# A change to a kernel

A Trainium2 kernel in raw Bass. Each change is traced through the code before it is run; then its result is given, and at the end why.

## The reference

~~~python
import numpy as np
import jax
import jax.numpy as jnp
def _softmax(x, axis=-1):
    return jax.nn.softmax(x, axis=axis)
def _gelu(x):
    return jax.nn.gelu(x, approximate=True)
def _silu(x):
    return jax.nn.silu(x)
def _sigmoid(x):
    return jax.nn.sigmoid(x)
def _layernorm(x, axis=-1, eps=1e-05):
    m = jnp.mean(x, axis=axis, keepdims=True)
    v = jnp.var(x, axis=axis, keepdims=True)
    return (x - m) / jnp.sqrt(v + eps)
def _scatter_add(tgt, idx, src, axis=0):
    return tgt.at[idx].add(src)
def _segment_sum(src, seg, n):
    return jax.ops.segment_sum(src, seg, n)
kernel_name = 'mk_gnn_preln_d2_gnn_r32_623a99'
def setup_inputs(seed: int=0):
    np.random.seed(seed)
    _w = jnp.asarray
    def _rec_inputs():
        import jax
        import jax.numpy as jnp
        _gk = jax.random.key(seed)
        x = -0.000202 + 1 * jax.random.normal(jax.random.fold_in(_gk, 1), (3125, 64), jnp.float32)
        _s = jax.random.randint(jax.random.fold_in(_gk, 2), (50000,), 0, 3125, jnp.int32)
        _d = jax.random.randint(jax.random.fold_in(_gk, 3), (50000,), 0, 3125, jnp.int32)
        _loop = jnp.arange(3125, dtype=jnp.int32)
        src = jnp.concatenate([_s, _d, _loop])
        dst = jnp.concatenate([_d, _s, _loop])
        _o = jnp.argsort(dst, stable=True)
        src = src[_o]
        dst = dst[_o]
        edge_attr_64 = -8.16379e-05 + 0.999858 * jax.random.normal(jax.random.fold_in(_gk, 12), (103125, 64), jnp.float32)
        edge_weight = jax.random.uniform(jax.random.fold_in(_gk, 13), (103125,), jnp.float32, 0.0, 0.0625)
        return (x, src, dst, edge_attr_64, edge_weight)
    x, src, dst, edge_attr_64, edge_weight = _rec_inputs()
    def _L0_gnn_setup():
        import jax, jax.numpy as jnp
        import numpy as np
        N = 3125
        E = 50000
        DN = 64
        DE = 64
        def _w(k, shape):
            fan_in = shape[0]
            return jax.random.normal(k, shape, dtype=jnp.float32) / np.sqrt(fan_in)
        key = jax.random.key(seed)
        ks = jax.random.split(key, 12)
        x = jax.random.normal(ks[0], (N, DN), dtype=jnp.float32)
        e = jax.random.normal(ks[1], (E, DE), dtype=jnp.float32)
        senders = jax.random.randint(ks[2], (E,), 0, N)
        receivers = jax.random.randint(ks[3], (E,), 0, N)
        return {'x': x, 'e': e, 'senders': senders, 'receivers': receivers, 'We1': _w(ks[4], (DE + 2 * DN, DE)), 'be1': jnp.zeros((DE,), jnp.float32), 'We2': _w(ks[5], (DE, DE)), 'be2': jnp.zeros((DE,), jnp.float32), 'We3': _w(ks[6], (DE, DE)), 'be3': jnp.zeros((DE,), jnp.float32), 'Wn1': _w(ks[7], (DN + DE, DN)), 'bn1': jnp.zeros((DN,), jnp.float32), 'Wn2': _w(ks[8], (DN, DN)), 'bn2': jnp.zeros((DN,), jnp.float32), 'Wn3': _w(ks[9], (DN, DN)), 'bn3': jnp.zeros((DN,), jnp.float32)}
    _L0_gnn_all = _L0_gnn_setup()
    _L0_gnn_in = {k: v for k, v in _L0_gnn_all.items() if k in ('We1', 'be1', 'We2', 'be2', 'We3', 'be3', 'Wn1', 'bn1', 'Wn2', 'bn2', 'Wn3', 'bn3')}
    del _L0_gnn_all
    def _L1_gnn_setup():
        import jax, jax.numpy as jnp
        import numpy as np
        V = 3125
        C = 64
        D = 64
        W = 8
        DEG = 16
        E = V * DEG
        key = jax.random.key(seed)
        k = jax.random.split(key, 6)
        data = jax.random.normal(k[0], (V, C), dtype=jnp.float32)
        edge_src = jnp.repeat(jnp.arange(V, dtype=jnp.int32), DEG)
        edge_dst = jax.random.randint(k[1], (E,), 0, V, dtype=jnp.int32)
        edge_vals = jnp.full((E,), 1.0 / DEG, dtype=jnp.float32)
        var_u = 0.1 * jax.random.normal(k[2], (C, W), dtype=jnp.float32)
        var_c = 0.1 * jax.random.normal(k[3], (W,), dtype=jnp.float32)
        var_w = 0.1 * jax.random.normal(k[4], (W, C, D), dtype=jnp.float32)
        var_b = 0.1 * jax.random.normal(k[5], (D,), dtype=jnp.float32)
        return {'data': data, 'edge_src': edge_src, 'edge_dst': edge_dst, 'edge_vals': edge_vals, 'var_u': var_u, 'var_c': var_c, 'var_w': var_w, 'var_b': var_b}
    _L1_gnn_all = _L1_gnn_setup()
    _L1_gnn_in = {k: v for k, v in _L1_gnn_all.items() if k in ('var_u', 'var_c', 'var_w', 'var_b')}
    del _L1_gnn_all
    return {'x': x, 'src': src, 'dst': dst, 'edge_attr_64': edge_attr_64, 'edge_weight': edge_weight, 'L0_gnn_We1': _L0_gnn_in['We1'], 'L0_gnn_be1': _L0_gnn_in['be1'], 'L0_gnn_We2': _L0_gnn_in['We2'], 'L0_gnn_be2': _L0_gnn_in['be2'], 'L0_gnn_We3': _L0_gnn_in['We3'], 'L0_gnn_be3': _L0_gnn_in['be3'], 'L0_gnn_Wn1': _L0_gnn_in['Wn1'], 'L0_gnn_bn1': _L0_gnn_in['bn1'], 'L0_gnn_Wn2': _L0_gnn_in['Wn2'], 'L0_gnn_bn2': _L0_gnn_in['bn2'], 'L0_gnn_Wn3': _L0_gnn_in['Wn3'], 'L0_gnn_bn3': _L0_gnn_in['bn3'], 'L1_gnn_var_u': _L1_gnn_in['var_u'], 'L1_gnn_var_c': _L1_gnn_in['var_c'], 'L1_gnn_var_w': _L1_gnn_in['var_w'], 'L1_gnn_var_b': _L1_gnn_in['var_b']}
def reference(x, src, dst, edge_attr_64, edge_weight, L0_gnn_We1, L0_gnn_be1, L0_gnn_We2, L0_gnn_be2, L0_gnn_We3, L0_gnn_be3, L0_gnn_Wn1, L0_gnn_bn1, L0_gnn_Wn2, L0_gnn_bn2, L0_gnn_Wn3, L0_gnn_bn3, L1_gnn_var_u, L1_gnn_var_c, L1_gnn_var_w, L1_gnn_var_b):
    import jax
    import jax.numpy as jnp
    def _L0_gnn_ref(x, e, senders, receivers, We1, be1, We2, be2, We3, be3, Wn1, bn1, Wn2, bn2, Wn3, bn3):
        import jax, jax.numpy as jnp
        import numpy as np
        N = 3125
        E = 50000
        DN = 64
        DE = 64
        def _w(k, shape):
            fan_in = shape[0]
            return jax.random.normal(k, shape, dtype=jnp.float32) / np.sqrt(fan_in)
        h = jnp.concatenate([e, x[senders], x[receivers]], axis=-1)
        h = jax.nn.relu(h @ We1 + be1)
        h = jax.nn.relu(h @ We2 + be2)
        e_new = h @ We3 + be3
        agg = jax.ops.segment_sum(e_new, receivers, num_segments=N)
        g = jnp.concatenate([x, agg], axis=-1)
        g = jax.nn.relu(g @ Wn1 + bn1)
        g = jax.nn.relu(g @ Wn2 + bn2)
        x_new = g @ Wn3 + bn3
        return x_new
    def _L1_gnn_ref(data, edge_src, edge_dst, edge_vals, var_u, var_c, var_w, var_b):
        import jax, jax.numpy as jnp
        import numpy as np
        V = 3125
        C = 64
        D = 64
        W = 8
        DEG = 16
        E = V * DEG
        num_v = data.shape[0]
        x_u = data @ var_u
        x_v = data @ -var_u
        logits = x_u[edge_src] + x_v[edge_dst] + var_c
        q = jax.nn.softmax(logits, axis=-1)
        x_sep = data[edge_dst] * edge_vals[:, None]
        y = jnp.zeros((num_v, var_w.shape[-1]), dtype=data.dtype)
        for m in range(var_c.shape[0]):
            agg = jax.ops.segment_sum(q[:, m:m + 1] * x_sep, edge_src, num_segments=num_v)
            y = y + agg @ var_w[m]
        return y + var_b
    h = jnp.maximum(_layernorm(x, axis=-1), 0.0)
    x = x + _L0_gnn_ref(h, edge_attr_64, src, dst, L0_gnn_We1, L0_gnn_be1, L0_gnn_We2, L0_gnn_be2, L0_gnn_We3, L0_gnn_be3, L0_gnn_Wn1, L0_gnn_bn1, L0_gnn_Wn2, L0_gnn_bn2, L0_gnn_Wn3, L0_gnn_bn3)
    h = jnp.maximum(_layernorm(x, axis=-1), 0.0)
    x = x + _L1_gnn_ref(h, src, dst, edge_weight, L1_gnn_var_u, L1_gnn_var_c, L1_gnn_var_w, L1_gnn_var_b)
    return x
_drawn_inputs = setup_inputs
def setup_inputs(seed=0):
    import zlib
    import numpy as np
    out = dict(_drawn_inputs(seed))
    spreads = {'L0_gnn_be1': (0.0, 0.1),
     'L0_gnn_be2': (0.0, 0.1),
     'L0_gnn_be3': (0.0, 0.1),
     'L0_gnn_bn1': (0.0, 0.683),
     'L0_gnn_bn2': (0.0, 0.678),
     'L0_gnn_bn3': (0.0, 0.378)}
    factors = {'edge_weight': 8.0, 'L1_gnn_var_u': 8.0, 'L1_gnn_var_c': 8.0, 'L1_gnn_var_b': 2.732}
    for name, (base, spread) in spreads.items():
        noise = np.random.default_rng([zlib.crc32(name.encode()), seed]).standard_normal(out[name].shape)
        drawn = base * np.exp(spread * noise) if base else spread * noise
        out[name] = jnp.asarray(drawn.astype(out[name].dtype))
    for name, factor in factors.items():
        out[name] = (out[name] * factor).astype(out[name].dtype)
    return out
~~~

## The kernel

This version passes the check below. Parts that the changes do not touch are left out, as marked.

~~~python
from contextlib import ExitStack
import concourse.bass as bass
from concourse import mybir
F32 = mybir.dt.float32
I32 = mybir.dt.int32
BF16 = mybir.dt.bfloat16
I16 = mybir.dt.int16
ALU = mybir.AluOpType
ACT = mybir.ActivationFunctionType
AX_X = mybir.AxisListType.X
N = 3125
E = 103125
D = 64
M = 8
P = 125
NB = N // P
NT = E // P
TG = 3
NG = NT // TG
GE = TG * P
PAIRS = NG // 2
TRASH = N
ROWS = N + P
IC = 75
NIC = NT // IC
DC = D + 1
ZC = M * D
RB = 4
TURNS = NG // RB
WG = 64
WT = 16
CB = 4
NCH = -(-NB // CB)
CW = CB * P
EPS = 1e-5
ROUND = 1.5 * 2.0 ** 23
ZBACK = 3
PARTS = 3
TW = 256
def chunk_blocks(c):
    return range(c * CB, min(NB, c * CB + CB))
def chunk_cols(c):
    return c * CW, min(N, c * CW + CW)
def build_gnn(nc, a, out):
    tA = nc.dram_tensor("table_src", (N, D), F32, kind="Internal").ap()
    tB = nc.dram_tensor("table_dst", (N, D), F32, kind="Internal").ap()
    tU = nc.dram_tensor("table_logit_src", (N, M), F32, kind="Internal").ap()
    tV = nc.dram_tensor("table_logit_dst", (N, M), F32, kind="Internal").ap()
    tZ = nc.dram_tensor("table_value_dst", (N * M, D), F32, kind="Internal").ap()
    tV3 = nc.dram_tensor("table_logit_dst_parts", (N, PARTS * M), BF16, kind="Internal").ap()
    tK = nc.dram_tensor("sources_and_mod_p", (NT, 2, P), I16, kind="Internal").ap()
    tD = nc.dram_tensor("receivers", (E,), I16, kind="Internal").ap()
    tZrow = tZ.rearrange("(n m) f -> n (m f)", m=M)
    sum0 = [nc.dram_tensor(f"sum0_{q}", (ROWS, DC), F32, kind="Internal").ap() for q in range(TG)]
    sum1 = [nc.dram_tensor(f"sum1_{q}", (ROWS, D), F32, kind="Internal").ap() for q in range(TG)]
    with ExitStack() as ctx:
        def sb(name, shape, dt=F32):
            return ctx.enter_context(nc.sbuf_tensor(name, shape, dt))
        def sem(name):
            return ctx.enter_context(nc.semaphore(name))
        pair = [ctx.enter_context(nc.psum_tensor(f"banks{k}", [128, 1024], F32)) for k in range(4)]
# ... lines 62 to 71 left out
        wn2 = sb("wn2", [DC, D])
        wn3 = sb("wn3", [DC, D])
        w_z = sb("w_z", [D, M, D])
        w_u = sb("w_u", [DC, 2 * M])
        vb = sb("vb", [P, D])
        eps_col = sb("eps_col", [P, 1])
        ones = sb("ones", [1, P])
        iota_g = sb("iota_g", [P, WG])
        part = sb("part", [P, 1])
        src_i = sb("src_i", [P, NT + RB * TG], I32)
        dst_i = sb("dst_i", [P, NT + RB * TG], I32)
        src_f = sb("src_f", [P, NT])
        dst_f = sb("dst_f", [P, NT])
        wgt = sb("wgt", [P, NT])
# ... lines 86 to 113 left out
        X = sb("X", [128, RB, TG, 2 * D])
        Y = sb("Y", [P, 2, TG, D])
        XT = sb("XT", [128, RB, GE])
        H1 = sb("H1", [DC, RB, GE])
        H2 = sb("H2", [P, RB, TG, DC])
        KB = sb("KB", [P, RB, GE], I32)
        S = sb("S", [P, RB, TG, P])
        SL = sb("SL", [P, 2, TG, P])
        dd = sb("dd", [P, 4, TG])
        C = sb("C", [P, 2, TG, DC])
# ... lines 124 to 127 left out
        U = sb("U", [P, RB, TG, M])
        V = sb("V", [P, 2, TG, M])
        Z = sb("Z", [P, 2, TG, ZC])
        zero = Z[:].rearrange("p j q f -> p (j q f)")[:, 0:(NB + 1) * DC].rearrange("p (b f) -> p b f", f=DC)
        KBT = sb("KBT", [WG, RB, GE], I32)
        OT = sb("OT", [WG, RB, GE])
        BW = sb("BW", [WG, RB, D])
        VW = sb("VW", [WG, RB, PARTS, M], BF16)
        L = sb("L", [P, RB, TG, M])
        EX = sb("EX", [P, RB, TG, M])
        r4 = sb("r4", [P, 4, TG])
        r8 = sb("r8", [P, TG, NB])
        abf = ab[:].rearrange("p b f -> p (b f)")
        K2 = KB[:].rearrange("p j e -> p (j e)").bitcast(I16).rearrange("p (j q k e) -> p j q k e", q=TG, k=2, e=P)
        KBT2 = KBT[:].rearrange("n j e -> n (j e)").bitcast(I16)[:, 0:RB * GE].rearrange("n (j e) -> n j e", j=RB)
        TM = abf[:, RB * GE // 2:RB * GE // 2 + TG * NB * M].rearrange("p (q h m) -> p q h m", q=TG, m=M)
# ... lines 144 to 156 left out
        OLT = H2[:].rearrange("p j q f -> p (j q f)")[:, 0:RB * GE // 2].bitcast(BF16).rearrange(
            "p (j e) -> p j e", j=RB)
        HM = r8[:]
        flat = Z[:].rearrange("p j q f -> p (j q f)")
        at_oe, at_oh, at_end = RB * TG * WT * M, RB * TG * (WT * M + WG), RB * TG * (WT * M + WG + WT)
        Q = flat[:, 0:at_oe].rearrange("p (j q n m) -> p j q n m", j=RB, q=TG, m=M)
        OE = flat[:, at_oe:at_oh].rearrange("p (j q n) -> p j q n", j=RB, q=TG)
        OH = flat[:, at_oh:at_end].rearrange("p (j q n) -> p j q n", j=RB, q=TG)
        ZW = X[:, :, :, 0:D]
        R = XT
# ... lines 167 to 195 left out
        kb_load = [[sem(f"kb_load{l}_{j}") for j in range(RB)] for l in range(2)]
        bw_load = [sem(f"bw_load{j}") for j in range(RB)]
        zw_load = [sem(f"zw_load{j}") for j in range(RB)]
        f_T, f_XT, f_OT, f_h1, f_H1, f_h2, f_H2, f_OE, f_seg, f_acc, f_dd, f_chain, f_SL, f_cnt = (
            sem(f"f_{n}") for n in ("T", "XT", "OT", "h1", "H1", "h2", "H2", "OE", "seg", "acc", "dd", "chain", "SL", "cnt"))
        k_out = sem("k_out")
        v3_out = sem("v3_out")
        u_HM, u_log, u_max, u_sum, u_rec, u_scale, u_head, u_OH = (
            sem(f"u_{n}") for n in ("HM", "log", "max", "sum", "rec", "scale", "head", "OH"))
        u_OLT, u_cand, u_TM, u_sel = sem("u_OLT"), sem("u_cand"), sem("u_TM"), sem("u_sel")
        u_OT, u_V, u_S, u_L, u_EX, u_Q, u_R, u_RS, u_C, u_CS = (
            sem(f"u_{n}") for n in ("OT", "V", "S", "L", "EX", "Q", "R", "RS", "C", "CS"))
        slots_ready = [sem(f"slots_ready{l}") for l in range(2)]
        dve_g = [sem(f"dve_group{l}") for l in range(2)]
        act_g = [sem(f"act_group{l}") for l in range(2)]
        pe_g = [sem(f"pe_group{l}") for l in range(2)]
        D0_S, D0_SL, D0_CNT, D0_ONE, D0_OFF, D0_MUL, D0_IDX, D0_SUM, D0_C, DVE0 = *range(1, 10), 9
        A0_XT, A0_H1, A0_H2, ACT0 = 1, 2, 3, 3
# ... lines 214 to 219 left out
            def __init__(self):
                self.n, self.at = 0, {}
            def add(self, *names):
                for name in names:
                    self.n += 1
                    self.at[name] = self.n
# ... lines 226 to 264 left out
        def done_dve(eng, name):
            eng.wait_ge(dve_step, dv.at[name])
        def done_act(eng, name):
            eng.wait_ge(act_step, ac.at[name])
        def done_pe(eng, name):
            eng.wait_ge(pe_step, pe_.at[name])
        DEPTH = 6
        def over_groups(eng, body):
            for s in range(2 * RB):
                body(s // RB, s % RB)
            with eng.Fori(2, TURNS) as t:
                for j in range(RB):
                    body(t, j)
            for s in range(TURNS * RB, NG + DEPTH):
                body(s // RB, s % RB)
        def back(step, t, j, k):
            jk = (j - k) % RB
            tk = t + (j - k - jk) // RB
            if not isinstance(t, int) or 0 <= RB * tk + jk < NG:
                step(tk, jk)
        def done(eng, counter, t, j, k=0):
            g = RB * t + j - k
            if not isinstance(t, int) or g >= 0:
                eng.wait_ge(counter, g + 1)
        def load_flag(eng):
            eng.wait_ge(flag_ready, 1)
            return eng.value_load(flag_i[0:1, 0:1], min_val=0, max_val=1)
        edge_in = a["edge_attr_64"]
        nodes = "(b p) f -> p b f"
        WIN_SPAN = 21
        WL = 19
        block = ctx.enter_context(nc.Block())
        @block.sync
        def _(sp):
# ... lines 299 to 332 left out
            with sp.If(flag_):
                def rows0w(t, j):
# ... lines 335 to 344 left out
                    first = sp.value_load(first_of[0:1, bass.ds(g, 1), 0], min_val=0, max_val=N - WG)
                    sp.dma_start(BW[:, j, :], tB[bass.ds(first, WG), :]).then_inc(bw_load[j], 16)
                sp.wait_ge(table_out, 32)
                over_groups(sp, lambda t, j: back(rows0w, t, j, 0))
            with sp.Else():
                def rows0(i, j):
                    g = 2 * i + j
                    sp.wait_ge(pe_g[0], g * PE0 + P0_T)
                    sp.wait_ge(dve_g[0], g * DVE0 + D0_S)
                    sp.dma_start(X[0:P, j, :, 0:D], edge_in[bass.ds(g * GE, GE), :].rearrange("(q p) f -> p q f", p=P)
                                 ).then_inc(rows_in[0][j], 16)
                    sp.dma_start(KB[:, j, :], a["dst"][bass.ds(g * GE, GE)].partition_broadcast(P)
                                 ).then_inc(rows_in[0][j], 16)
# ... lines 358 to 366 left out
                done_dve(sp, ("u", b))
                sp.dma_start(tZrow[b * P:(b + 1) * P, :], zrow[:, b % 2, :]).then_inc(z_out[b % 2], 16)
            sp.dma_start(tU.rearrange(nodes, p=P), urow[:]).then_inc(table_out, 16)
            sp.dma_start(tV.rearrange(nodes, p=P), vrow[:]).then_inc(table_out, 16)
            done_dve(sp, "v3")
            sp.dma_start(tV3.rearrange(nodes, p=P), v_parts.rearrange("p b k m -> p b (k m)")).then_inc(v3_out, 16)
            flag_ = load_flag(sp)
            with sp.If(flag_):
                regs = [sp.alloc_register(f"first{k}") for k in range(1 + TG)]
                def rows1w(t, j, first):
                    done(sp, u_V, t, j, RB)
                    sp.sem_inc(sp_go, 1)
                    sp.dma_start(VW[:, j].rearrange("n k m -> n (k m)"), tV3[bass.ds(first, WG), :]
                                 ).then_inc(bw_load[j], 16)
                def rows1z(t, j, firsts):
                    done(sp, u_C, t, j, RB)
                    sp.sem_inc(sp_go, 1)
                    for q in range(TG):
                        sp.dma_start(ZW[:, j, q, :], tZ[bass.ds(firsts[q] * M, WT * M), :]).then_inc(zw_load[j], 16)
                sp.wait_ge(table_out, 64)
                sp.wait_ge(v3_out, 16)
                sp.wait_ge(z_out[0], 16 * (NB - NB // 2))
                sp.wait_ge(z_out[1], 16 * (NB // 2))
                def body1w(t, j):
                    if isinstance(t, int) and RB * t + j >= NG + ZBACK:
                        return
                    sp.load(regs, first_of[0:1, bass.ds(RB * t + j, 1), :])
                    firsts = ([sp.snap(regs[0], min_val=0, max_val=N - WG)]
                              + [sp.snap(r, min_val=0, max_val=N - WT) for r in regs[1:]])
                    back(lambda t, j: rows1w(t, j, firsts[0]), t, j, 0)
                    back(lambda t, j: rows1z(t, j, firsts[1:]), t, j, ZBACK)
                over_groups(sp, body1w)
            with sp.Else():
                def rows1(i, j):
                    g = 2 * i + j
                    sp.wait_ge(dve_g[1], g * DVE1 + D1_S)
                    sp.dma_start(KB[:, j, :], a["src"][bass.ds(g * GE, GE)].partition_broadcast(P)
                                 ).then_inc(rows_in[1][j], 16)
# ... lines 405 to 435 left out
            def gathers0w(t, j):
                done(pool, slots_ready[0], t, j)
                pool.sem_inc(pool_go, 1)
                for q in range(TG):
                    pool.indirect_dma_start(X[0:P, j, q, D:2 * D], None, tA,
                                            bass.IndirectOffsetOnAxis(ap=slot_s[:, j, q:q + 1], axis=0)
                                            ).then_inc(gat_a[0][j][q], 16)
            def scatters1w(t, j):
                done(pool, u_CS, t, j)
                for q in range(TG):
                    pool.wait_ge(scat[1][q], 16 * (RB * t + j))
                    pool.sem_inc(retired[1], 1)
                    pool.indirect_dma_start(sum1[q], bass.IndirectOffsetOnAxis(ap=slot_c[:, j, q:q + 1], axis=0),
                                            C1[:, j, q, :], None, compute_op=ALU.add).then_inc(scat[1][q], 16)
            def body1w(t, j):
                back(scatters1w, t, j, 5)
# ... lines 452 to 468 left out
            def scatters(l, i, j):
                g = 2 * i + j
                for q in range(TG):
                    pool.wait_ge(scat[l][q], 16 * g)
                    pool.sem_inc(retired[l], 1)
                pool.wait_ge(dve_g[l], g * (DVE0, DVE1)[l] + (D0_C, D1_C)[l] + 2 * (DVE0, DVE1)[l])
                pool.sem_inc(pool_go, 1)
                for q in range(TG):
                    pool.indirect_dma_start((sum0, sum1)[l][q],
                                            bass.IndirectOffsetOnAxis(ap=slot_c[:, j, q:q + 1], axis=0),
                                            (C, C1)[l][:, j, q, :], None, compute_op=ALU.add
                                            ).then_inc(scat[l][q], 16)
# ... lines 481 to 503 left out
        def _(act):
            def norm_std(name, var):
                done_dve(act, var)
                act.activation(st[:, 2], st[:, 1], ACT.Sqrt, bias=eps_col[:, 0:1], scale=1.0 / D).then_inc(act_step, 1)
            def slots(l, i, j):
                g = 2 * i + j
                act.copy(slot_s[:, j, :], src_i[:, bass.ds(g * TG, TG)])
                act.copy(slot_d[:, j, :], dst_i[:, bass.ds(g * TG, TG)]).then_inc(slots_ready[l], 1)
            norm_std("std", "var")
            for c in range(NCH):
# ... lines 514 to 516 left out
            def group0(i, j):
                g = 2 * i + j
                act.wait_ge(pe_g[0], (g + 2) * PE0 + P0_T)
                act.copy(XT[:, j, :], bank[j % 2][:, 0:GE]).then_inc(act_g[0], 1)
                slots(0, i + 1, j)
                act.wait_ge(pe_g[0], (g + 2) * PE0 + P0_H1)
                act.activation(H1[0:D, j, :], bank[2 + j % 2][0:D, 0:GE], ACT.Relu).then_inc(act_g[0], 1)
                act.wait_ge(pe_g[0], (g + 2) * PE0 + P0_H2)
                act.activation(H2[:, j, :, 0:D], bank[4 + j % 2][0:P, 0:TG * D].rearrange("p (q f) -> p q f", q=TG),
                               ACT.Relu).then_inc(act_g[0], 1)
            done_dve(act, "padd")
            done_dve(act, ("turned_f", 5))
            act.sem_inc(act_g[0], 2 * ACT0)
            act.sem_inc(act_g[1], 2 * ACT1)
            def slots_w(l, t, j):
                act.copy(slot_s[:, j, :], src_i[:, bass.ds((RB * t + j) * TG, TG)]).then_inc(slots_ready[l], 1)
            def turned_w(t, j):
                done(act, f_T, t, j)
                done(act, f_h1, t, j, RB)
                act.copy(XT[:, j, :], bank[j % 2][:, 0:GE]).then_inc(f_XT, 1)
                slots_w(0, t + 1, j)
            def hidden1_w(t, j):
                done(act, f_h1, t, j)
                done(act, f_h2, t, j, RB)
                act.activation(H1[0:D, j, :], bank[2 + j % 2][0:D, 0:GE], ACT.Relu).then_inc(f_H1, 1)
            def hidden2_w(t, j):
                done(act, f_h2, t, j)
                done(act, f_seg, t, j, RB)
                act.activation(H2[:, j, :, 0:D], bank[4 + j % 2][0:P, 0:TG * D].rearrange("p (q f) -> p q f", q=TG),
                               ACT.Relu).then_inc(f_H2, 1)
            def sources0_w(t, j):
                done(act, f_SL, t, j, RB)
                act.dma_start(KB[:, j, :], a["src"][bass.ds((RB * t + j) * GE, GE)].partition_broadcast(P)
                              ).then_inc(kb_load[0][j], 16)
            def body0w(t, j):
                back(sources0_w, t, j, -2)
                back(turned_w, t, j, 0)
                back(hidden1_w, t, j, 1)
                back(hidden2_w, t, j, 2)
# ... lines 556 to 575 left out
            for s, to in (("g1", hT), ("g2", nT2)):
                for c in range(NCH):
                    lo, hi = chunk_cols(c)
                    done_pe(act, (s, c))
                    act.activation(to[0:D, lo:hi], bank[c % 2][0:D, 0:hi - lo], ACT.Relu).then_inc(act_step, 1)
            norm_std("std'", "var'")
            for c in range(NCH):
# ... lines 583 to 585 left out
            def group1(i, j):
                g = 2 * i + j
                act.wait_ge(dve_g[1], (g + 2) * DVE1 + D1_SUB)
                act.activation(EX[:, j], L[:, j], ACT.Exp).then_inc(act_g[1], 1)
                act.wait_ge(pe_g[1], (g + 2) * PE1 + P1_C)
                slots(1, i + 1, j)
            def exps_w(t, j):
                done(act, u_L, t, j)
                done(act, u_Q, t, j, RB)
                act.activation(EX[:, j], L[:, j], ACT.Exp).then_inc(u_EX, 1)
            def reduced_w(t, j):
                done(act, u_R, t, j)
                done(act, u_C, t, j, RB)
                act.copy(R[:, j, :], bank[2 + j % 2][:, 0:GE]).then_inc(u_RS, 1)
            def combined_w(t, j):
                g = RB * t + j
                done(act, u_C, t, j)
                act.wait_ge(retired[1], TG * g)
                act.copy(slot_c[:, j, :], slot_all[:, bass.ds(g * TG, TG)])
                act.copy(C1[:, j], bank[5][0:P, 0:TG * D].rearrange("p (q f) -> p q f", q=TG)).then_inc(u_CS, 1)
            def rows1_w(t, j):
                at = bass.ds((RB * t + j) * GE, GE)
                done(act, u_OT, t, j, RB)
                act.dma_start(KBT2[:, j, :], tD[at].partition_broadcast(WG)).then_inc(kbt_load[1][j], 16)
                done(act, u_S, t, j, RB)
                done(act, u_OLT, t, j, RB)
                act.dma_start(K2[:, j].rearrange("p q k e -> p (q k e)"),
                              tK[bass.ds((RB * t + j) * TG, TG)].rearrange("t k p -> (t k p)").partition_broadcast(P)
                              ).then_inc(kb_load[1][j], 16)
            def body1w(t, j):
                back(rows1_w, t, j, -2)
                back(reduced_w, t, j, 4)
                back(combined_w, t, j, 5)
                back(exps_w, t, j, 1)
            flag_ = load_flag(act)
            with act.If(flag_):
                act.wait_ge(f_dd, 1)
                act.wait_ge(k_out, 48)
                rows1_w(0, 0)
                rows1_w(0, 1)
# ... lines 626 to 634 left out
        def _(dve):
            def step(ins):
                ins.then_inc(dve_step, 1)
            windows = [0]
            def win(ins):
                windows[0] += 1
                ins.then_inc(win_dve, 1)
                dve.wait_ge(win_dve, windows[0])
# ... lines 643 to 652 left out
                step(dve.reciprocal(st[:, 3], st[:, 2]))
                done_dve(dve, "rstd" + t)
                step(dve.tensor_tensor(h[:], h[:], st[:, 3].unsqueeze(2).to_broadcast([P, NB, D]), ALU.mult))
                done_dve(dve, "norm" + t)
                step(dve.tensor_scalar(h[:], h[:], 0.0, None, ALU.max))
            dve.memset(eps_col[:], EPS)
            win(dve.memset(ones[:], 1.0))
            win(dve.memset(sT[:], 0.0))
            dve.wait_ge(idx_in, 48)
            step(dve.tensor_copy(raw[:, 0:2], rawi))
            def blocks_of(to, from_, names):
                step(dve.tensor_scalar(to, from_, 1.0 / P, -(P - 1) / 2.0 / P, ALU.mult, ALU.add))
                done_dve(dve, names[0])
                step(dve.tensor_scalar(to, to, ROUND, None, ALU.add))
                done_dve(dve, names[1])
                step(dve.tensor_scalar(to, to, -ROUND, None, ALU.add))
                done_dve(dve, names[2])
# ... lines 670 to 737 left out
            def equal_rows(l, i, j, keys):
# ... lines 739 to 743 left out
                dve.tensor_tensor(S[:, j], KB[:, j, :].rearrange("p (q f) -> p q f", q=TG),
                                  kf.unsqueeze(2).to_broadcast([P, TG, P]), ALU.is_equal).then_inc(s, 1)
                dve.wait_ge(s, base + D0_S)
                dve.tensor_tensor(SL[:, 0], S[:, j], tri[:].unsqueeze(1).to_broadcast([P, TG, P]),
# ... lines 748 to 751 left out
                dve.tensor_scalar(dd[:, 1], dd[:, 0], 1.0, None, ALU.min).then_inc(s, 1)
                dve.tensor_scalar(dd[:, 2], kf, -1.0, trash[:, 0:1], ALU.mult, ALU.add).then_inc(s, 1)
                dve.wait_ge(s, base + D0_OFF)
                dve.tensor_tensor(dd[:, 3], dd[:, 1], dd[:, 2], ALU.mult).then_inc(s, 1)
                dve.wait_ge(s, base + D0_MUL)
                dve.wait_ge(retired[l], TG * g)
                dve.tensor_tensor(slot_c[:, j, :], dd[:, 3], kf, ALU.add).then_inc(s, 1)
            def group0(i, j):
                g = 2 * i + j
                base = (g + 2) * DVE0
                equal_rows(0, i, j, dst_f)
                for q in range(TG):
                    dve.wait_ge(gat_a[0][j][q], (i + 1) * 16)
                    dve.wait_ge(gat_b[0][j][q], (i + 1) * 16)
                dve.tensor_tensor(X[0:P, j, :, D:2 * D], X[0:P, j, :, D:2 * D], Y[:, j], ALU.add).then_inc(dve_g[0], 1)
                dve.wait_ge(pe_g[0], (g + 2) * PE0 + P0_C)
                dve.tensor_copy(C[:, j], bank[6 + j % 2][0:P, 0:TG * DC].rearrange("p (q f) -> p q f", q=TG)
                                ).then_inc(dve_g[0], 1)
            def window_t(t, j):
                dve.wait_ge(kbt_load[0][j], (t + 1) * 16)
                done(dve, f_h1, t, j, RB)
                dve.tensor_scalar(OT[:, j, :], KBT[:, j, :], base_p[0:WG, bass.ds(RB * t + j, 1)], None,
                                  ALU.is_equal).then_inc(f_OT, 1)
            def window_e(t, j):
                done(dve, f_seg, t, j, RB)
                dve.tensor_tensor(OE[:, j], iota_g[:].unsqueeze(1).to_broadcast([P, TG, WG]),
                                  rel_g[:, bass.ds((RB * t + j) * TG, TG)].unsqueeze(2).to_broadcast([P, TG, WG]),
                                  ALU.is_equal).then_inc(f_OE, 1)
            def add_window(t, j):
                done(dve, f_seg, t, j)
                done(dve, f_acc, t, j, 1)
                first = dve.value_load(first_of[0:1, bass.ds(RB * t + j, 1), 0], min_val=0, max_val=N - WG)
                to = sT[:, bass.ds(first, WG)]
                dve.tensor_tensor(to, to, bank[6 + j % 2][0:DC, 0:WG], ALU.add).then_inc(f_acc, 1)
            def same_before(t, j):
                g = RB * t + j
                dve.wait_ge(kb_load[0][j], (t + 1) * 16)
                done(dve, f_cnt, t, j, 2)
                for q in range(TG):
                    last = dve.scalar_tensor_tensor(out=SL[:, j % 2, q, :], in0=KB[:, j, q * P:(q + 1) * P],
                                                    scalar=src_f[:, bass.ds(g * TG + q, 1)], in1=tri[:],
                                                    op0=ALU.is_equal, op1=ALU.mult)
                last.then_inc(f_SL, 1)
            def count_before(t, j):
                g = RB * t + j
                done(dve, f_SL, t, j)
                dve.tensor_reduce(counts[:, bass.ds(g * TG, TG)], SL[:, j % 2], AX_X, ALU.add).then_inc(f_cnt, 1)
            def body0w(t, j):
                back(window_t, t, j, 0)
                back(same_before, t, j, 1)
                back(window_e, t, j, 2)
                back(count_before, t, j, 1)
                back(add_window, t, j, 3)
            flag_ = load_flag(dve)
            with dve.If(flag_):
# ... lines 807 to 810 left out
                dve.tensor_scalar(counts[:], counts[:], 1.0, None, ALU.min).then_inc(f_chain, 1)
                dve.tensor_scalar(base[:], src_f[:], -1.0, trash[:, 0:1], ALU.mult, ALU.add).then_inc(f_chain, 1)
                dve.wait_ge(f_chain, 2)
                dve.tensor_tensor(base[:], base[:], counts[:], ALU.mult).then_inc(f_chain, 1)
                dve.wait_ge(f_chain, 3)
                dve.tensor_tensor(slot_all[:], base[:], src_f[:], ALU.add).then_inc(f_dd, 1)
            with dve.Else():
                with dve.Fori(0, PAIRS) as i:
# ... lines 819 to 843 left out
            def group1(i, j):
# ... lines 845 to 852 left out
                dve.wait_ge(s, base + D1_LOG)
                dve.tensor_reduce(r4[:, 0], L[:, j], AX_X, ALU.max).then_inc(s, 1)
                dve.wait_ge(s, base + D1_MAX)
                dve.tensor_tensor(L[:, j], L[:, j], r4[:, 0].unsqueeze(2).to_broadcast([P, TG, M]),
                                  ALU.subtract).then_inc(s, 1)
                dve.wait_ge(act_g[1], (g + 2) * ACT1 + A1_EXP)
                dve.tensor_reduce(r4[:, 1], EX[:, j], AX_X, ALU.add).then_inc(s, 1)
                dve.wait_ge(s, base + D1_SUM)
                dve.reciprocal(r4[:, 2], r4[:, 1]).then_inc(s, 1)
                dve.wait_ge(s, base + D1_REC)
                dve.tensor_tensor(r4[:, 3], r4[:, 2], wgt[:, bass.ds(g * TG, TG)], ALU.mult).then_inc(s, 1)
                dve.wait_ge(s, base + D1_QS)
                dve.tensor_tensor(EX[:, j], EX[:, j], r4[:, 3].unsqueeze(2).to_broadcast([P, TG, M]),
# ... lines 866 to 896 left out
            def window1_t(t, j):
                dve.wait_ge(kbt_load[1][j], (t + 1) * 16)
                done(dve, u_V, t, j, RB)
                dve.tensor_scalar(OT1[:, j, :], KBT2[:, j, :], base_p[0:WG, bass.ds(RB * t + j, 1)], None,
                                  ALU.is_equal).then_inc(u_OT, 1)
            def sources_t(t, j):
                dve.wait_ge(kb_load[1][j], (t + 1) * 16)
                done(dve, u_cand, t, j, RB)
                dve.tensor_scalar(OLT[:, j, :].rearrange("p (q e) -> p q e", q=TG), K2[:, j, :, 1, :], part[:, 0:1], None, ALU.is_equal).then_inc(u_OLT, 1)
            def block_mask(t, j):
                done(dve, u_TM, t, j, 1)
                dve.tensor_tensor(HM, iota_g[:, 0:NB].unsqueeze(1).to_broadcast([P, TG, NB]),
                                  src_hi[:, bass.ds((RB * t + j) * TG, TG)].unsqueeze(2).to_broadcast([P, TG, NB]),
                                  ALU.is_equal).then_inc(u_HM, 1)
            def choose(t, j):
                done(dve, u_HM, t, j)
                done(dve, u_cand, t, j)
                done(dve, u_sel, t, j, 1)
                cand = pair[3 * (j % 2)][0:P, 0:TG * TW].rearrange("p (q n) -> p q n", q=TG)[:, :, 0:NB * M]
                dve.tensor_tensor(TM, cand.rearrange("p q (h m) -> p q h m", m=M),
                                  HM.unsqueeze(3).to_broadcast([P, TG, NB, M]), ALU.mult).then_inc(u_TM, 1)
            def source_logits(t, j):
                done(dve, u_TM, t, j)
                dve.tensor_reduce(U[:, j], TM.rearrange("p q h m -> p q m h"), AX_X, ALU.add).then_inc(u_sel, 1)
            def same_source(t, j):
                kf = src_f[:, bass.ds((RB * t + j) * TG, TG)]
                dve.wait_ge(kb_load[1][j], (t + 1) * 16)
                done(dve, u_R, t, j, RB)
                dve.tensor_tensor(S[:, j], K2[:, j, :, 0, :],
                                  kf.unsqueeze(2).to_broadcast([P, TG, P]), ALU.is_equal).then_inc(u_S, 1)
            def logits(t, j):
                done(dve, u_sel, t, j)
                done(dve, u_V, t, j)
                done(dve, u_EX, t, j, RB)
                dve.tensor_tensor(L[:, j], U[:, j], bank[4][0:P, 0:TG * M].rearrange(
                    "p (q m) -> p q m", q=TG), ALU.add).then_inc(u_log, 1)
            def logits_max(t, j):
                done(dve, u_log, t, j)
                dve.tensor_reduce(r4[:, 0], L[:, j], AX_X, ALU.max).then_inc(u_max, 1)
            def logits_less_max(t, j):
                done(dve, u_max, t, j)
                dve.tensor_tensor(L[:, j], L[:, j], r4[:, 0].unsqueeze(2).to_broadcast([P, TG, M]),
                                  ALU.subtract).then_inc(u_L, 1)
            def exp_sums(t, j):
                done(dve, u_EX, t, j)
                dve.tensor_reduce(r4[:, 1], EX[:, j], AX_X, ALU.add).then_inc(u_sum, 1)
            def edge_weights(t, j):
                done(dve, u_sum, t, j)
                dve.reciprocal(r4[:, 2], r4[:, 1]).then_inc(u_rec, 1)
            def edge_scales(t, j):
                done(dve, u_rec, t, j)
                dve.tensor_tensor(r4[:, 3], r4[:, 2], wgt[:, bass.ds((RB * t + j) * TG, TG)],
                                  ALU.mult).then_inc(u_scale, 1)
            def head_weights(t, j):
                done(dve, u_scale, t, j)
                dve.tensor_tensor(EX[:, j], EX[:, j], r4[:, 3].unsqueeze(2).to_broadcast([P, TG, M]),
                                  ALU.mult).then_inc(u_head, 1)
            def tile_window(t, j):
                done(dve, u_Q, t, j, RB)
                dve.tensor_tensor(OH[:, j], iota_g[:, 0:WT].unsqueeze(1).to_broadcast([P, TG, WT]),
                                  rel_t[:, bass.ds((RB * t + j) * TG, TG)].unsqueeze(2).to_broadcast([P, TG, WT]),
                                  ALU.is_equal).then_inc(u_OH, 1)
            def window_weights(t, j):
                done(dve, u_head, t, j)
                done(dve, u_OH, t, j)
                done(dve, u_R, t, j, RB)
                dve.tensor_tensor(Q[:, j], OH[:, j].unsqueeze(3).to_broadcast([P, TG, WT, M]),
                                  EX[:, j].unsqueeze(2).to_broadcast([P, TG, WT, M]), ALU.mult).then_inc(u_Q, 1)
            def body1w(t, j):
                back(sources_t, t, j, 0)
                back(window1_t, t, j, 0)
                back(exp_sums, t, j, 3)
                back(block_mask, t, j, 1)
                back(edge_weights, t, j, 3)
                back(choose, t, j, 1)
                back(edge_scales, t, j, 3)
                back(source_logits, t, j, 1)
                back(head_weights, t, j, 3)
                back(tile_window, t, j, 3)
                back(logits, t, j, 1)
                back(window_weights, t, j, 3)
                back(logits_max, t, j, 1)
                back(same_source, t, j, 1)
                back(logits_less_max, t, j, 1)
            flag_ = load_flag(dve)
            with dve.If(flag_):
                over_groups(dve, body1w)
            with dve.Else():
                with dve.Fori(0, PAIRS) as i:
# ... lines 986 to 997 left out
        def _(pe):
            def turn_nodes(name, from_, width, act_name):
                for c in range(NCH):
                    if c >= 2:
                        done_act(pe, (act_name, c - 2))
                    for n, b in enumerate(chunk_blocks(c)):
                        last = pe.transpose(bank[c % 2][0:width, n * P:(n + 1) * P], from_(b), ident[0:P, 0:P])
                    last.then_inc(pe_step, 1)
# ... lines 1006 to 1052 left out
            def turn_w(t, j):
                pe.wait_ge(x_load[j], (t + 1) * 16)
                for q in range(TG):
                    pe.wait_ge(gat_a[0][j][q], (t + 1) * 16)
                done(pe, f_XT, t, j, 2)
                for q in range(TG):
                    last = pe.transpose(bank[j % 2][:, q * P:(q + 1) * P], X[0:P, j, q, :], ident[0:P, 0:P])
                last.then_inc(f_T, 1)
            def layer1_w(t, j):
                done(pe, f_OT, t, j)
                pe.wait_ge(bw_load[j], (t + 1) * 16)
                done(pe, f_XT, t, j)
                done(pe, f_H1, t, j, 2)
                pe.matmul(bank[2 + j % 2][0:D, 0:GE], w_ex[:], XT[:, j, :], start=True, stop=False)
                pe.matmul(bank[2 + j % 2][0:D, 0:GE], BW[:, j, :], OT[:, j, :], start=False, stop=True
                          ).then_inc(f_h1, 1)
            def layer2_w(t, j):
                done(pe, f_H1, t, j)
                done(pe, f_H2, t, j, 2)
                for q in range(TG):
                    last = pe.matmul(bank[4 + j % 2][0:P, q * D:(q + 1) * D], H1[:, j, q * P:(q + 1) * P], w2[:],
                                     start=True, stop=True)
                last.then_inc(f_h2, 1)
            def segment_w(t, j):
                done(pe, f_H2, t, j)
                done(pe, f_OE, t, j)
                done(pe, f_acc, t, j, 2)
                for q in range(TG):
                    last = pe.matmul(bank[6 + j % 2][0:DC, 0:WG], H2[:, j, q, :], OE[:, j, q, :],
                                     start=(q == 0), stop=(q == TG - 1))
                last.then_inc(f_seg, 1)
            def body0w(t, j):
                back(turn_w, t, j, 0)
                back(layer1_w, t, j, 1)
                back(layer2_w, t, j, 2)
                back(segment_w, t, j, 3)
# ... lines 1089 to 1144 left out
            def group1(i, j):
                g = 2 * i + j
                pe.wait_ge(dve_g[1], (g + 2) * DVE1 + D1_Z)
                for q in range(TG):
                    for m in range(M):
                        last = pe.matmul(bank[6 + j % 2][0:P, q * D:(q + 1) * D], S[:, j, q, :],
                                         Z[:, j, q, m * D:(m + 1) * D], start=(m == 0), stop=(m == M - 1))
                last.then_inc(pe_g[1], 1)
            def logits_w(t, j):
                done(pe, u_OT, t, j)
                pe.wait_ge(bw_load[j], (NG - j + RB - 1) // RB * 16 + (t + 1) * 16)
                done(pe, u_log, t, j, 1)
                for q in range(TG):
                    for k in range(PARTS):
                        last = pe.matmul(bank[4][0:P, q * M:(q + 1) * M], OT1[:, j, q * P:(q + 1) * P],
                                         VW[:, j, k, :], start=(k == 0), stop=(k == PARTS - 1))
                last.then_inc(u_V, 1)
            def candidates_w(t, j):
                done(pe, u_OLT, t, j)
                done(pe, u_TM, t, j, 2)
                for q in range(TG):
                    for k in range(PARTS):
                        last = pe.matmul(pair[3 * (j % 2)][0:P, q * TW:q * TW + NB * M],
                                         OLT[:, j, q * P:(q + 1) * P], u_parts[:, k, :],
                                         start=(k == 0), stop=(k == PARTS - 1))
                last.then_inc(u_cand, 1)
            def reduce_w(t, j):
                done(pe, u_Q, t, j)
                done(pe, u_S, t, j)
                done(pe, u_RS, t, j, 2)
                for q in range(TG):
                    last = pe.matmul(bank[2 + j % 2][:, q * P:(q + 1) * P], Q[:, j, q].rearrange("p n m -> p (n m)"),
                                     S[:, j, q, :], start=True, stop=True)
                last.then_inc(u_R, 1)
            def combine_w(t, j):
                done(pe, u_RS, t, j)
                pe.wait_ge(zw_load[j], (t + 1) * 16 * TG)
                done(pe, u_CS, t, j, 1)
                for q in range(TG):
                    last = pe.matmul(bank[5][0:P, q * D:(q + 1) * D], R[:, j, q * P:(q + 1) * P],
                                     ZW[:, j, q, :], start=True, stop=True)
                last.then_inc(u_C, 1)
            def body1w(t, j):
                back(logits_w, t, j, 1)
                back(candidates_w, t, j, 0)
                back(reduce_w, t, j, 4)
                back(combine_w, t, j, 5)
# ... lines 1192 to 1200 left out
NAMES = ["x", "src", "dst", "edge_attr_64", "edge_weight", "L0_gnn_We1", "L0_gnn_be1", "L0_gnn_We2", "L0_gnn_be2",
         "L0_gnn_We3", "L0_gnn_be3", "L0_gnn_Wn1", "L0_gnn_bn1", "L0_gnn_Wn2", "L0_gnn_bn2", "L0_gnn_Wn3",
         "L0_gnn_bn3", "L1_gnn_var_u", "L1_gnn_var_c", "L1_gnn_var_w", "L1_gnn_var_b"]
def kernel(**inputs):
# ... lines 1205 to 1210 left out
    for name in NAMES:
        v = _np.ascontiguousarray(inputs[name])
        arrays[f"in_{name}"] = v
        aps[name] = nc.dram_tensor(f"in_{name}", v.shape, _mybir.dt.from_np(v.dtype), kind="ExternalInput").ap()
    out = nc.dram_tensor("out_0", (N, D), _mybir.dt.float32, kind="ExternalOutput").ap()
# ... lines 1216 to 1219 left out
~~~

## The check

Each version is built for the chip and then run in the instruction-level simulator with its race detector on. The run must end, and the outputs must be finite and agree with the reference within bounds. A version can fail by a data race, a semaphore race, a deadlock, NaN or inf, wrong values, a read of memory that it has not written, or a refusal by the build. The simulator fills memory that was never written with NaN and refuses most reads of bytes that still belong to an earlier tile. The race detector takes semaphore waits and drains, with what follows from them, as order. Queue order serves between TensorE's matmuls and transposes, except in the row-tile case below; on another engine it does not order a compute instruction's write after an earlier compute instruction's read, whatever the distance. It also counts as data races, when nothing orders them, two engines on one PSUM bank and 32-partition quadrant, reads included; two matmuls from different row tiles of one tiling mode into one bank and quadrant; and two Pool instructions in which different Q7 cores both read or both write the same 16 partitions, the cores being counted from each operand's start partition. A wait on an engine's compute instruction covers its earlier compute instructions. Most reads of SBUF or PSUM bytes last written under another tensor's name are refused, padding included.

## Change 1, to the kernel above

~~~diff
--- before.py
+++ after.py
@@ -75,6 +75,7 @@
         w_u = sb("w_u", [DC, 2 * M])
         vb = sb("vb", [P, D])
         eps_col = sb("eps_col", [P, 1])
+        one_col = sb("one_col", [P, 1])
         ones = sb("ones", [1, P])
         iota_g = sb("iota_g", [P, WG])
         part = sb("part", [P, 1])
@@ -200,11 +201,11 @@
             sem(f"f_{n}") for n in ("T", "XT", "OT", "h1", "H1", "h2", "H2", "OE", "seg", "acc", "dd", "chain", "SL", "cnt"))
         k_out = sem("k_out")
         v3_out = sem("v3_out")
-        u_HM, u_log, u_max, u_sum, u_rec, u_scale, u_head, u_OH = (
-            sem(f"u_{n}") for n in ("HM", "log", "max", "sum", "rec", "scale", "head", "OH"))
+        u_HM, u_log, u_max, u_sum, u_scale, u_head, u_OH = (
+            sem(f"u_{n}") for n in ("HM", "log", "max", "sum", "scale", "head", "OH"))
         u_OLT, u_cand, u_TM, u_sel = sem("u_OLT"), sem("u_cand"), sem("u_TM"), sem("u_sel")
-        u_OT, u_V, u_S, u_L, u_EX, u_Q, u_R, u_RS, u_C, u_CS = (
-            sem(f"u_{n}") for n in ("OT", "V", "S", "L", "EX", "Q", "R", "RS", "C", "CS"))
+        u_D, u_OT, u_V, u_S, u_L, u_EX, u_Q, u_R, u_RS, u_C, u_CS = (
+            sem(f"u_{n}") for n in ("D", "OT", "V", "S", "L", "EX", "Q", "R", "RS", "C", "CS"))
         slots_ready = [sem(f"slots_ready{l}") for l in range(2)]
         dve_g = [sem(f"dve_group{l}") for l in range(2)]
         act_g = [sem(f"act_group{l}") for l in range(2)]
@@ -370,6 +371,7 @@
             sp.dma_start(tV.rearrange(nodes, p=P), vrow[:]).then_inc(table_out, 16)
             done_dve(sp, "v3")
             sp.dma_start(tV3.rearrange(nodes, p=P), v_parts.rearrange("p b k m -> p b (k m)")).then_inc(v3_out, 16)
+            sp.wait_ge(v3_out, 16)
             flag_ = load_flag(sp)
             with sp.If(flag_):
                 regs = [sp.alloc_register(f"first{k}") for k in range(1 + TG)]
@@ -384,7 +386,6 @@
                     for q in range(TG):
                         sp.dma_start(ZW[:, j, q, :], tZ[bass.ds(firsts[q] * M, WT * M), :]).then_inc(zw_load[j], 16)
                 sp.wait_ge(table_out, 64)
-                sp.wait_ge(v3_out, 16)
                 sp.wait_ge(z_out[0], 16 * (NB - NB // 2))
                 sp.wait_ge(z_out[1], 16 * (NB // 2))
                 def body1w(t, j):
@@ -603,11 +604,21 @@
                 act.wait_ge(retired[1], TG * g)
                 act.copy(slot_c[:, j, :], slot_all[:, bass.ds(g * TG, TG)])
                 act.copy(C1[:, j], bank[5][0:P, 0:TG * D].rearrange("p (q f) -> p q f", q=TG)).then_inc(u_CS, 1)
+            def differences(t, j):
+                act.wait_ge(kb_load[1][j], (t + 1) * 16)
+                done(act, u_R, t, j, RB)
+                for q in range(TG):
+                    last = act.activation(S[:, j, q, :], K2[:, j, q, 0, :], ACT.Abs,
+                                          bias=src_f[:, bass.ds((RB * t + j) * TG + q, 1)], scale=-1.0)
+                last.then_inc(u_D, 1)
+            def same_source(t, j):
+                done(act, u_D, t, j)
+                act.activation(S[:, j], S[:, j], ACT.Relu, bias=one_col[:, 0:1], scale=-1.0).then_inc(u_S, 1)
             def rows1_w(t, j):
                 at = bass.ds((RB * t + j) * GE, GE)
                 done(act, u_OT, t, j, RB)
                 act.dma_start(KBT2[:, j, :], tD[at].partition_broadcast(WG)).then_inc(kbt_load[1][j], 16)
-                done(act, u_S, t, j, RB)
+                done(act, u_D, t, j, RB)
                 done(act, u_OLT, t, j, RB)
                 act.dma_start(K2[:, j].rearrange("p q k e -> p (q k e)"),
                               tK[bass.ds((RB * t + j) * TG, TG)].rearrange("t k p -> (t k p)").partition_broadcast(P)
@@ -615,7 +626,9 @@
             def body1w(t, j):
                 back(rows1_w, t, j, -2)
                 back(reduced_w, t, j, 4)
+                back(differences, t, j, 1)
                 back(combined_w, t, j, 5)
+                back(same_source, t, j, 1)
                 back(exps_w, t, j, 1)
             flag_ = load_flag(act)
             with act.If(flag_):
@@ -656,6 +669,7 @@
                 done_dve(dve, "norm" + t)
                 step(dve.tensor_scalar(h[:], h[:], 0.0, None, ALU.max))
             dve.memset(eps_col[:], EPS)
+            dve.memset(one_col[:], 1.0)
             win(dve.memset(ones[:], 1.0))
             win(dve.memset(sT[:], 0.0))
             dve.wait_ge(idx_in, 48)
@@ -918,12 +932,6 @@
             def source_logits(t, j):
                 done(dve, u_TM, t, j)
                 dve.tensor_reduce(U[:, j], TM.rearrange("p q h m -> p q m h"), AX_X, ALU.add).then_inc(u_sel, 1)
-            def same_source(t, j):
-                kf = src_f[:, bass.ds((RB * t + j) * TG, TG)]
-                dve.wait_ge(kb_load[1][j], (t + 1) * 16)
-                done(dve, u_R, t, j, RB)
-                dve.tensor_tensor(S[:, j], K2[:, j, :, 0, :],
-                                  kf.unsqueeze(2).to_broadcast([P, TG, P]), ALU.is_equal).then_inc(u_S, 1)
             def logits(t, j):
                 done(dve, u_sel, t, j)
                 done(dve, u_V, t, j)
@@ -940,12 +948,9 @@
             def exp_sums(t, j):
                 done(dve, u_EX, t, j)
                 dve.tensor_reduce(r4[:, 1], EX[:, j], AX_X, ALU.add).then_inc(u_sum, 1)
-            def edge_weights(t, j):
+            def edge_scales(t, j):
                 done(dve, u_sum, t, j)
-                dve.reciprocal(r4[:, 2], r4[:, 1]).then_inc(u_rec, 1)
-            def edge_scales(t, j):
-                done(dve, u_rec, t, j)
-                dve.tensor_tensor(r4[:, 3], r4[:, 2], wgt[:, bass.ds((RB * t + j) * TG, TG)],
+                dve.tensor_tensor(r4[:, 3], wgt[:, bass.ds((RB * t + j) * TG, TG)], r4[:, 1],
                                   ALU.mult).then_inc(u_scale, 1)
             def head_weights(t, j):
                 done(dve, u_scale, t, j)
@@ -967,7 +972,6 @@
                 back(window1_t, t, j, 0)
                 back(exp_sums, t, j, 3)
                 back(block_mask, t, j, 1)
-                back(edge_weights, t, j, 3)
                 back(choose, t, j, 1)
                 back(edge_scales, t, j, 3)
                 back(source_logits, t, j, 1)
@@ -976,7 +980,6 @@
                 back(logits, t, j, 1)
                 back(window_weights, t, j, 3)
                 back(logits_max, t, j, 1)
-                back(same_source, t, j, 1)
                 back(logits_less_max, t, j, 1)
             flag_ = load_flag(dve)
             with dve.If(flag_):
~~~

### Trace

1. Hunks in order.
   - `one_col` [P,1] F32 is added to SBUF.
   - `u_rec` goes and `u_D` comes, so the semaphore count is unchanged.
   - SP: `sp.wait_ge(v3_out, 16)` moves above `load_flag`.
   - ACT: `differences` (reads K2, `src_f`; writes S; increments `u_D`) and `same_source` (S in place; increments `u_S`) are added. `rows1_w` waits on `u_D` instead of `u_S`, and `body1w` gains two calls.
   - DVE: memset of `one_col`; `same_source` removed; `edge_weights` (the reciprocal) removed; `edge_scales` now waits on `u_sum` and multiplies `wgt` by `r4[:, 1]`. Two calls leave `body1w`.

2. `one_col`: who writes it before ACT reads it? `dve.memset(one_col[:], 1.0)` follows the `eps_col` memset. ACT's `norm_std` does `done_dve(act, var)` on a much later DVE step, a compute instruction, and a wait on an engine's compute instruction covers its earlier compute instructions. The write is ordered, and four bytes per partition is small growth.

3. The moved `v3_out` wait. The DMA just above it increments by 16 on both branches, so the wait is met whichever way the flag goes. SP stalls a little earlier and no wait is lost.

4. Arithmetic of the new S. `differences` computes Abs(-1·K2 + `src_f`), the distance between two integer node ids below 3126, exact in fp32. `same_source` computes Relu(1 − distance): distance 0 gives 1, distance 1 or more gives 0. That equals the old `ALU.is_equal`. The bias is a [P,1] fp32 operand of 125 partitions, and the I16 input is in SBUF. The Trainium skill's ScalarE page gives func(scale·in + bias), so the operand forms fit.

5. `src_f` as an ACT operand: DVE writes it before the aggregates. In the flag branch ACT first does `act.wait_ge(f_dd, 1)`, and `f_dd` is raised by the DVE instruction that reads `src_f`. Ordered.

6. Is S ordered between ACT and PE? Group 0: `done(act, u_R, 0, 0, 4)` has g = -4 and waits for nothing; `differences` waits `kb_load[1][0]` ≥ 16, writes S[:,0], `u_D` becomes 1. `same_source` waits `u_D` ≥ 1, which covers the read-after-write within ACT, then raises `u_S` to 1. PE `reduce_w` waits `u_S` ≥ 1. Group 4 reuses slot 0: `u_R` ≥ 1 means PE has read S of group 0, which itself came after `u_S`. For NG = 275 the last group, 274, uses slot 2 and waits `u_R` ≥ 271, group 270, the same slot. No hole there. Whether some omitted alias shares S's bytes is not shown.

7. K2 reuse: `rows1_w` for g+2 overwrites slot (g+2)%4. It waits `u_D` ≥ g−1, the `differences` of group g−2, and `u_OLT` of the same group. Those are the two readers of K2. Each reader waited on `kb_load` for its group before incrementing, so the next increment of `kb_load` cannot meet an earlier wait. For g = 2, group 4 waits `u_D` ≥ 1 and `u_OLT` ≥ 1. Neither a data race nor a semaphore race appears.

8. Could the longer ACT queue close a cycle? Body s on ACT: rows1(s+2), reduced(s−4), differences(s−1), combined(s−5), same_source(s−1), exps(s−1).
   - rows1(s+2) needs `differences`(s−2), issued in body s−1, and `sources_t`(s−2), DVE body s−2.
   - reduced(s−4) needs PE reduce(s−4), which needs `u_S` of s−4 (ACT body s−3) and `u_Q` of s−4 (DVE body s−1).
   - differences(s−1) needs reduce(s−5), PE body s−1.
   - combined(s−5) needs PE combine(s−5) in body s, which needs `u_RS` of s−5, ACT body s−1.
   - exps(s−1) needs `u_L`(s−1), DVE body s, which needs `u_V`(s−1), the first PE step of body s.
   - DVE body s needs exps(s−3), ACT body s−2.

   Each dependency points to an earlier body or to an earlier place in the same one, so the order is acyclic. At s = 5: differences(4) needs reduce(0), done in PE body 4.

9. Waits that left DVE with its `same_source`: `kb_load` and `u_R` for group s−5. `sources_t` still waits `kb_load`. `window_weights` keeps its own `done(dve, u_R, t, j, RB)` for Q, and `tile_window` keeps `u_Q`. Of the printed DVE writes, Q and S were the ones needing PE's reduce to have finished; S now belongs to ACT, which waits itself.

10. `r4` hazards after the reciprocal is gone. `edge_scales`(g) waits `u_sum` ≥ g+1 and reads `r4[:, 1]`. The next writer, exp_sums(g+1), is issued after `head_weights`(g), which waited `u_scale` ≥ g+1. That wait covers the earlier read. `r4[:, 3]` is read by `head_weights`(g), and `window_weights`(g) waits `u_head` before the next `edge_scales`. Ordered.

11. Value of `edge_scales`. The old pair was `reciprocal(r4[:, 2], r4[:, 1])` and then `r4[:, 2]` times `wgt`, that is weight / sum. The new instruction is `dve.tensor_tensor(r4[:, 3], wgt[...], r4[:, 1], ALU.mult)`, that is weight · sum. Does another line compensate? `exp_sums` still writes the plain sum of EX. `head_weights` multiplies EX by `r4[:, 3]`. `window_weights`, `reduce_w` and `combine_w` apply no further scale. So the head weight becomes exp · sum · weight where the softmax needs exp · weight / sum, a factor of sum² too large.

12. Size of the factor: with the maximum subtracted, the sum over M = 8 heads lies between 1 and 8. With logits 0.5 below the maximum on one head and negligible elsewhere, sum ≈ 1.61 and sum² ≈ 2.6; with eight equal heads it is 64. `L1_gnn_var_u` times 8 makes the logits sharp but not one-hot on every edge. About 33 edges feed each node, so most rows are affected.

13. Is this path the one that runs? The changed functions are in `with dve.If(flag_)`. The receivers are sorted, a group has GE = 375 edges at about 33 per node, so about 11 or 12 nodes against a window of WG = 64. A tile of 125 edges covers about 4 or 5 nodes against WT = 16. The flag's computation is omitted, but windows of these sizes are built for these inputs. The `Else` group1 still divides through `dve.reciprocal`, which confirms what the result should be.

14. Weighing. The new S path, K2 reuse, `r4` reuse and the cross-engine order all close. The build has legal operands throughout. The certain fault is arithmetic: `ALU.mult` with the sum where division is needed. The values stay finite (sum² ≤ 64). The forecast is a run that ends without a race and disagrees with the reference in the second layer.

Verdict before the run: it gives wrong values (chance of passing: 3 in 100).

### Result

The version gave wrong values.

~~~text
output 0 (3125, 64): relative error 1.241e+00 (under 2e-2 is asked for); farthest at (372, 43): 68.94181060791016 for 9.745708465576172
~~~

## Trying a fix

Step 11 found this fault: the relative error 1.241e+00 of output 0, with 68.94181060791016 for 9.745708465576172 at (372, 43), fits `edge_scales` using `ALU.mult`. A repair must restore the quotient of `wgt` by `r4[:, 1]` in that instruction, without the separate reciprocal.

~~~diff
--- before.py
+++ after.py
@@ -952,5 +952,5 @@
                 done(dve, u_sum, t, j)
                 dve.tensor_tensor(r4[:, 3], wgt[:, bass.ds((RB * t + j) * TG, TG)], r4[:, 1],
-                                  ALU.mult).then_inc(u_scale, 1)
+                                  ALU.divide).then_inc(u_scale, 1)
             def head_weights(t, j):
                 done(dve, u_scale, t, j)
~~~

With `wgt` first and the sum second, `ALU.divide` yields weight over sum, which `head_weights` multiplies into `EX`. The sum is at least 1, so no division by zero arises. Operands, waits and increments stay as they are, so no new race or count appears. The remaining risks are a refusal of a two-tensor divide by the build and a second fault hidden in the new `S` path; both look small. Chance of passing: 88 in 100.

The patched version was refused by the build.

~~~text
DOES NOT COMPILE: (TensorTensor: I-4271)Source Kernel "kernel:"File "kernel.py",line 953 [INTERNAL_ERROR] [NCC_IXCG966] Instruction engine check failed (DVE)
 6# 0x000055DCDBBFE59B in bin/walrus_driver
[cut]
~~~

### A second try, on top of the first

The first try named the right fault, the missing quotient, but its patch fell short: the build ends in NCC_IXCG966, "Instruction engine check failed (DVE)", for a TensorTensor at line 953, which is likely the `edge_scales` instruction, the only one patched. The message is cut, and no value was computed. The DVE instruction takes `ALU.mult` but evidently not `ALU.divide` between two tensors. The change dropped `edge_weights`, the `dve.reciprocal` that made the quotient from a product. A repair can supply that reciprocal, with a wait or an explicit drain between it and the product, since DVE queue order alone does not make the value visible. `edge_scales` itself can hold both. Counting `u_sum` twice per group, 2g + 1 for the sum and 2g + 2 for the reciprocal, avoids another semaphore beside `u_D`.

~~~diff
--- before.py
+++ after.py
@@ -950,7 +950,10 @@
                 dve.tensor_reduce(r4[:, 1], EX[:, j], AX_X, ALU.add).then_inc(u_sum, 1)
             def edge_scales(t, j):
-                done(dve, u_sum, t, j)
-                dve.tensor_tensor(r4[:, 3], wgt[:, bass.ds((RB * t + j) * TG, TG)], r4[:, 1],
-                                  ALU.divide).then_inc(u_scale, 1)
+                g = RB * t + j
+                dve.wait_ge(u_sum, 2 * g + 1)
+                dve.reciprocal(r4[:, 2], r4[:, 1]).then_inc(u_sum, 1)
+                dve.wait_ge(u_sum, 2 * g + 2)
+                dve.tensor_tensor(r4[:, 3], r4[:, 2], wgt[:, bass.ds(g * TG, TG)],
+                                  ALU.mult).then_inc(u_scale, 1)
             def head_weights(t, j):
                 done(dve, u_scale, t, j)
~~~

Reciprocal and product are the forms that the passing kernel built, and they give weight over sum. Every increment of `u_sum` is issued by DVE after the wait before it, so the counts 2g + 1 and 2g + 2 are exact. `head_weights` waits on `u_scale` before the next group rewrites `r4[:, 1]` or `r4[:, 2]`. The risks left are a use of `u_sum` in a left-out line and a fault in the ACT path that no run has yet cleared of races. Chance of passing: 92 in 100.

The patched version passed the check.

The run confirms that the reciprocal and the product restore the values; it does not test the need for the wait between them, and the patched version was not run on a chip. The patch cures the fault. It gives up the merge into one instruction, and no other DVE work stands any longer between the reciprocal and the product. The first try's "must restore the quotient" "in that instruction, without the separate reciprocal" is false: two instructions do it.

## Why change 1 failed

The deciding rule is the reference's `jax.nn.softmax`, set against the kernel's code: each exponential is divided by the sum over the heads. Before the change, `edge_weights` with its `dve.reciprocal` supplied that division. The build's refusal points to a second rule, inferred from a cut message and a patch that altered the operation alone: `dve.tensor_tensor` does not take `ALU.divide` here, so the patch forms the quotient from a reciprocal and a product. A chip would execute the same wrong multiplication (not run).

The trace in hindsight. The forecast was right, and step 11 decided it: the scale was followed to the output and nothing downstream compensated. Recounted numbers hold: exp(-0.5) gives a sum of 1.61 and a square of 2.6; 103125 / 3125 = 33 edges per node; group 274 in slot 2 waits for `u_R` at 271.

Step 13 rested on the omitted computation of the flag. The result settles it: the `Else` branch's `group1` keeps `dve.reciprocal`, so the wrong values come from the `If` branch. Step 6 left open an unseen alias of S. The patched version keeps `differences`, `same_source`, `one_col` and the moved `v3_out` wait, so those held in the simulator.

To carry over. When a change merges a reciprocal and a multiply into one instruction, check that the remaining operation still divides, or that a later line does, by following the scale to the output; and check that the engine takes the operation that the merge would need.
